# Attention-output normalisation and gate clamp moved from the vector engine to GpSimd, double-buffered `On`, and retimed feed-forward, row-sum and layer-norm slots

A Trainium2 kernel in raw Bass, reviewed for correctness before it was run.

## The reference

~~~python
import numpy as np
import jax
import jax.numpy as jnp
def _softmax(x, axis=-1):
    return jax.nn.softmax(x, axis=axis)
def _gelu(x):
    return jax.nn.gelu(x, approximate=True)
def _silu(x):
    return jax.nn.silu(x)
def _sigmoid(x):
    return jax.nn.sigmoid(x)
def _layernorm(x, axis=-1, eps=1e-05):
    m = jnp.mean(x, axis=axis, keepdims=True)
    v = jnp.var(x, axis=axis, keepdims=True)
    return (x - m) / jnp.sqrt(v + eps)
def _scatter_add(tgt, idx, src, axis=0):
    return tgt.at[idx].add(src)
def _segment_sum(src, seg, n):
    return jax.ops.segment_sum(src, seg, n)
kernel_name = 'mk_recurrent_d1_jaxref_r2_9a3359'
def setup_inputs(seed: int=0):
    np.random.seed(seed)
    _w = jnp.asarray
    def _L0_attn_setup():
        import jax, jax.numpy as jnp
        import numpy as np
        D_MODEL = 512
        N_HEADS = 16
        D_K = D_MODEL // N_HEADS
        WINDOW = 256
        NEG_INF = -1e+30
        key = jax.random.key(seed)
        ks = jax.random.split(key, 9)
        d = D_MODEL
        scale = 0.02
        return {'x': jax.random.normal(ks[0], (1, 1024, d), dtype=jnp.float32), 'Wq': jax.random.normal(ks[1], (d, d), dtype=jnp.float32) * scale, 'bq': jax.random.normal(ks[2], (d,), dtype=jnp.float32) * scale, 'Wk': jax.random.normal(ks[3], (d, d), dtype=jnp.float32) * scale, 'bk': jax.random.normal(ks[4], (d,), dtype=jnp.float32) * scale, 'Wv': jax.random.normal(ks[5], (d, d), dtype=jnp.float32) * scale, 'bv': jax.random.normal(ks[6], (d,), dtype=jnp.float32) * scale, 'Wo': jax.random.normal(ks[7], (d, d), dtype=jnp.float32) * scale, 'bo': jax.random.normal(ks[8], (d,), dtype=jnp.float32) * scale}
    _L0_attn_in = _L0_attn_setup()
    def _L0_ffn_setup():
        import jax, jax.numpy as jnp
        import numpy as np
        MAX_VAL = 100.0
        key = jax.random.key(seed)
        k1, k2, k3 = jax.random.split(key, 3)
        B, S, D_IN, D_OUT = (4, 4096, 512, 512)
        x = jax.random.normal(k1, (B, S, D_IN), dtype=jnp.float32)
        weights = jax.random.normal(k2, (D_OUT, D_IN), dtype=jnp.float32)
        scale = jnp.ones((D_OUT,), dtype=jnp.float32)
        bias = jax.random.normal(k3, (D_OUT,), dtype=jnp.float32)
        return {'x': x, 'weights': weights, 'scale': scale, 'bias': bias}
    _L0_ffn_in = _L0_ffn_setup()
    _d = {'L0_attn_x': _L0_attn_in['x'], 'L0_attn_Wq': _L0_attn_in['Wq'], 'L0_attn_bq': _L0_attn_in['bq'], 'L0_attn_Wk': _L0_attn_in['Wk'], 'L0_attn_bk': _L0_attn_in['bk'], 'L0_attn_Wv': _L0_attn_in['Wv'], 'L0_attn_bv': _L0_attn_in['bv'], 'L0_attn_Wo': _L0_attn_in['Wo'], 'L0_attn_bo': _L0_attn_in['bo'], 'L0_ffn_weights': _L0_ffn_in['weights'], 'L0_ffn_scale': _L0_ffn_in['scale'], 'L0_ffn_bias': _L0_ffn_in['bias']}
    _x0 = _d['L0_attn_x']
    _d['L0_attn_x'] = jax.random.normal(jax.random.fold_in(jax.random.key(seed), 1), (8, 1024, 512), dtype=_x0.dtype)
    del _x0
    return _d
def reference(L0_attn_x, L0_attn_Wq, L0_attn_bq, L0_attn_Wk, L0_attn_bk, L0_attn_Wv, L0_attn_bv, L0_attn_Wo, L0_attn_bo, L0_ffn_weights, L0_ffn_scale, L0_ffn_bias):
    def _L0_attn_ref(x, Wq, bq, Wk, bk, Wv, bv, Wo, bo):
        import jax, jax.numpy as jnp
        import numpy as np
        D_MODEL = 512
        N_HEADS = 16
        D_K = D_MODEL // N_HEADS
        WINDOW = 256
        NEG_INF = -1e+30
        B, L, D = x.shape
        H, dk, W = (N_HEADS, D_K, WINDOW)
        def proj(Wm, bm):
            y = jnp.einsum('bld,ed->ble', x, Wm) + bm
            return y.reshape(B, L, H, dk).transpose(0, 2, 1, 3)
        q = proj(Wq, bq)
        k = proj(Wk, bk)
        v = proj(Wv, bv)
        scores = jnp.einsum('bhid,bhjd->bhij', q, k) / jnp.sqrt(jnp.asarray(dk, x.dtype))
        if W < L:
            im = jnp.arange(L) % W
            tile_mask = im[:, None] >= im[None, :]
            scores = jnp.where(tile_mask, scores, NEG_INF)
        probs = jax.nn.softmax(scores, axis=-1)
        attn = jnp.einsum('bhij,bhjd->bhid', probs, v)
        out = attn.transpose(0, 2, 1, 3).reshape(B, L, D)
        out = jnp.einsum('bld,ed->ble', out, Wo) + bo
        return out
    def _L0_ffn_ref(x, weights, scale, bias):
        import jax, jax.numpy as jnp
        import numpy as np
        MAX_VAL = 100.0
        w = (weights >= 0.0).astype(x.dtype) * 2.0 - 1.0
        y = jnp.einsum('bsi,oi->bso', x, w)
        y = y * scale + bias
        y = jnp.clip(y, -MAX_VAL, MAX_VAL)
        return y
    x = L0_attn_x
    xn = _layernorm(x, axis=-1)
    s = _L0_attn_ref(xn, L0_attn_Wq, L0_attn_bq, L0_attn_Wk, L0_attn_bk, L0_attn_Wv, L0_attn_bv, L0_attn_Wo, L0_attn_bo)
    g = _silu(_L0_ffn_ref(xn, L0_ffn_weights, L0_ffn_scale, L0_ffn_bias))
    x = x + s * g
    return x
_drawn_inputs = setup_inputs
def setup_inputs(seed=0):
    import zlib
    import numpy as np
    out = dict(_drawn_inputs(seed))
    spreads = {'L0_ffn_scale': (1.0, 0.2)}
    factors = {'L0_attn_bq': 22.212, 'L0_attn_bk': 64.0, 'L0_ffn_bias': 3.253}
    for name, (base, spread) in spreads.items():
        noise = np.random.default_rng([zlib.crc32(name.encode()), seed]).standard_normal(out[name].shape)
        drawn = base * np.exp(spread * noise) if base else spread * noise
        out[name] = jnp.asarray(drawn.astype(out[name].dtype))
    for name, factor in factors.items():
        out[name] = (out[name] * factor).astype(out[name].dtype)
    return out
~~~

## The kernel before

This version passed the check below.

Parts that the change does not touch are left out, as marked.

~~~python
from contextlib import ExitStack
import numpy as np
import concourse.bass as bass
from concourse import mybir
P = 128
B, L, D = 8, 1024, 512
H, DK = 16, 32
NG = 4
NT = 8
NQS = 2
GN = B * NG
NU = GN * NQS
NTILE = B * NT
SW = 32.0
SQ = SW / (DK ** 0.5)
SS = 1.0 / (SW * SW)
EPS = 1e-5
MAXV = 100.0
BIGM = 32768.0
NPT = 8
NSLOT = 6
NXS = 6
NPS = 3
ALU = mybir.AluOpType
ACT = mybir.ActivationFunctionType
AX = mybir.AxisListType
# ... lines 27 to 29 left out
S_TILES, S_FIRST = [], {}
T_TILES, T_FIRST, T_LAST = [], {}, {}
for _n in range(NU):
    S_FIRST[_n] = len(S_TILES)
    for _qi in range(4):
        for _part in range(_n % NQS + 1):
            _w = 512 if _part < _n % NQS else (_qi + 1) * P
            _heads = max(h for h in (1, 2, 4) if h * _w <= 512)
            S_TILES += [(_n, _qi, _part, _w, range(j, j + _heads)) for j in range(0, 4, _heads)]
    for _kb in range(4 * (_n % NQS) + 4):
        _w = 512 - max(0, P * (_kb - 4 * (_n % NQS)))
        _heads = max(h for h in (1, 2, 4) if h * _w <= 512)
        T_FIRST[_n, _kb] = len(T_TILES)
        T_TILES += [(_n, _kb, _w, range(j, j + _heads)) for j in range(0, 4, _heads)]
        T_LAST[_n, _kb] = len(T_TILES) - 1
S_FIRST[NU] = len(S_TILES)
T_FIRST[NU, 0] = len(T_TILES)
RING = [i for i, (n, kb, w, hs) in enumerate(T_TILES) if kb > 0]
ADD_P = [i for i in RING if T_TILES[i][1] < 4 * (T_TILES[i][0] % NQS) + 2]
ADD_V = [i for i in RING if T_TILES[i][1] >= 4 * (T_TILES[i][0] % NQS) + 2]
RING_AT = {i: k for k, i in enumerate(RING)}
ADD_P_AT = {i: k for k, i in enumerate(ADD_P)}
ADD_V_AT = {i: k for k, i in enumerate(ADD_V)}
ADD_P_END = [sum(1 for i in ADD_P if T_TILES[i][0] <= n) for n in range(4)]
ADD_V_END = [sum(1 for i in ADD_V if T_TILES[i][0] <= n) for n in range(4)]
def adds_p(n):
    return ADD_P_END[n % 2] + ADD_P_END[1] * (n // 2)
def adds_v(n):
    return ADD_V_END[n % 2] + ADD_V_END[1] * (n // 2)
def units(n):
    return 12 * (n // 2) + 4 * (n % 2)
SL = len(T_TILES) // GN
def at_s(i):
    m = S_TILES[i][0]
    return SL * (m // 2 - 1) + (11 if m % 2 else 0) + i - S_FIRST[m]
def at_t(i):
    return i + 0.3
def at_pv(n, kb):
    return at_t(T_LAST[n, kb]) + 1.3
def wish(kind, a, b):
    if kind == "x":
        return (-84 if b < 4 else -72) + b if a == 0 else 4 * SL * a + (-80 + b if b < 4 else -64 + b)
    if kind == "qk":
        return (-76, -72, -60, -56)[b] if a == 0 else SL * (a - 2) + (6, 13, 21, 29)[b]
    if kind == "v":
        return -37 + 4.4 * b if a == 0 else 4 * SL * a - 74 + 8.5 * b
    if kind == "f":
        return 4 * SL * (a + 1) - 14 + 10.5 * b
    if kind == "o":
        return wish("f", a, b) + 7
    if kind == "b":
        return -20
    return at_t(T_FIRST[a + 1, 0]) + 5
LEN = {"x": 0.6, "qk": 3.45, "v": 3.45, "f": 2.3, "o": 3.7, "sm": 1.2, "b": 3.0}
PJ, PJ_ORDER, PJ_INDEX = {}, [], {}
_todo = sorted((wish(k, a, b), (k, a, b)) for k, na, nb in (
    ("x", B, NT), ("qk", GN, 4), ("v", B, NT), ("f", B, NT), ("o", B, NT), ("sm", NU, 1), ("b", 1, 1))
    for a in range(na) for b in range(nb))
_free = -999.0
while _todo:
    _now = max(_free, _todo[0][0])
    _pick = next((x for x in _todo[:24] if x[0] <= _now + 0.01 and x[1][0] == "sm"), _todo[0])
    _todo.remove(_pick)
    PJ[_pick[1]] = max(_now, _pick[0])
    PJ_INDEX[_pick[1]] = len(PJ_ORDER)
    PJ_ORDER.append(_pick[1])
    _free = PJ[_pick[1]] + LEN[_pick[1][0]]
def at(kind, a, b=0):
    return PJ[kind, a, b]
def past(kind, a, b=0):
    return PJ[kind, a, b] + LEN[kind]
def at_gate(i, k):
    first = past("f", *divmod(i, NT)) + 0.5
    return first + k / 4 * min(4.5, past("o", *divmod(i, NT)) + 0.3 - first)
def at_ln(hb):
    b, h = divmod(hb, 2)
    x0 = at("x", b, 4 * h)
    return (x0 - 10, x0 - 5) if b == 0 else (x0 - 14, x0 - 6) if h == 0 else (x0 - 9, x0 - 4)
def in_time(*strands):
    heads = [[next(s, None), s] for s in strands]
    while True:
        now = min((h[0] for h in heads if h[0] is not None), default=None)
        if now is None:
            return
        for h in heads:
            if h[0] == now:
                h[0] = next(h[1], None)
                break
class Line:
    def __init__(self, eng):
        self.eng, self.met = eng, {}
    def wait_ge(self, sem, value):
        if value > self.met.get(id(sem), 0):
            self.met[id(sem)] = value
            self.eng.wait_ge(sem, value)
def build(nc, x, wqT, wkT, wvT, woT, wfT, bqk_in, bvc_in, bo_in, fsc, fbi, idf, mqk, zrow, out):
    ctx = ExitStack()
    with ctx:
        def sb(name, shape, dt):
            return ctx.enter_context(nc.sbuf_tensor(name, shape, dt))
        def pb(name, shape, dt):
            return ctx.enter_context(nc.psum_tensor(name, shape, dt))
        def sm(name):
            return ctx.enter_context(nc.semaphore(name))
        Wh = {k: sb(f"wh_{k}", [P, 4, D], F16) for k in "qkvo"}
        Wl = {k: sb(f"wl_{k}", [P, 4, D], F16) for k in "qkvo"}
        Wf = sb("wf", [P, 4, D], F16)
        xTh = [sb(f"xTh{i}", [P, 4, L], F16) for i in range(2)]
        xTl = [sb(f"xTl{i}", [P, 4, L], F16) for i in range(2)]
        QK = [sb(f"QK{i}", [P, 2, 2, 4, 512], F16) for i in range(2)]
        sg = sb("sg", [P, 4, L], F16)
        V = sb("V", [P, NSLOT, NT, P], F32)
        acc = sb("acc", [P, 2, 4, 512], F32)
        PT = sb("PT", [P, NPT, 512], F32)
        Onh = sb("Onh", [P, NSLOT, L], F16)
        Onl = sb("Onl", [P, NSLOT, L], F16)
        xs = sb("xs", [P, NXS, D], F32)
        xr = [sb(f"xr{i}", [P, D], F32) for i in range(2)]
        Y = sb("Y", [P, D], F32)
        U = [sb(f"U{i}", [P, D], F32) for i in range(2)]
        On = sb("On", [P, 512], F32)
        R = sb("R", [P, 512], F32)
        fsb = sb("fsb", [P, D], F32)
        fbb = sb("fbb", [P, D], F32)
        identf = sb("identf", [P, P], F32)
        ones = sb("ones", [P, DK], F32)
        row32 = sb("row32", [P, P], F16)
        brow = sb("brow", [P, D], F16)
        bqk0 = sb("bqk0", [P, 2, NG], F32)
        bqk = sb("bqk", [P, 2, NG], F32)
        st6 = sb("st6", [P, 4, 6], F32)
        mv = sb("mv", [P, 4, 2], F32)
        rs = sb("rs", [P, 3, 4], F32)
        ab = sb("ab", [P, 2, 2, 4], F32)
        mx = sb("mx", [P, 2, 2, 16], F32)
        a16 = sb("a16", [P, 2, 32], F16)
        aT = sb("aT", [P, 2, 32], F16)
        rc = sb("rc", [P, 16], F32)
        bvc = U[0][:, :].rearrange("p (c k) -> p c k", c=4)
        bob = U[1]
        pS = [pb(f"pS{i}", [P, 512], F32) for i in range(NPS)]
        pT = [pb(f"pT{i}", [P, 512], F32) for i in range(2)]
        pO = pb("pO", [P, 512], F32)
        pJ = [pb(f"pJ{i}", [P, 512], F32) for i in range(2)]
        s_id, s_const = sm("s_id"), sm("s_const")
        s_w = {k: sm(f"s_w{k}") for k in "qkvfo"}
        s_x = [sm(f"s_x{i}") for i in range(NXS)]
        s_r = [sm(f"s_r{i}") for i in range(2)]
# ... lines 178 to 187 left out
        s_T, s_p, s_ap, s_av, s_pv = sm("s_T"), sm("s_p"), sm("s_ap"), sm("s_av"), sm("s_pv")
        s_or, s_rc, s_R, s_on, s_oh, s_ol = sm("s_or"), sm("s_rc"), sm("s_R"), sm("s_on"), sm("s_oh"), sm("s_ol")
        s_y2, s_y3, s_th, s_u, s_f = sm("s_y2"), sm("s_y3"), sm("s_th"), sm("s_u"), sm("s_f")
        x_view = x.rearrange("b (w t r) d -> b t w r d", w=4, t=NT)
        o_view = out.rearrange("b (w t r) d -> b t w r d", w=4, t=NT)
# ... lines 193 to 196 left out
        N_CONST = 16 * 7
        def placed(gn, half):
            return s_pl[half], 13 * 16 * (gn + 1)
        def v_parts(b):
            g = 0
            while g < NG:
                s = (NG * b + g) % NSLOT
                n = min(NG - g, NSLOT - s)
                yield g, s, n
                g += n
        def bank(kind, a, b=0):
            return pJ[PJ_INDEX[kind, a, b] % 2]
        def taken(kind, a, b):
            return {"x": (s_xl, NT * a + b + 1), "qk": (s_ql, 4 * a + b + 1), "v": (s_v, NT * a + b + 1),
                    "f": (s_y1, NT * a + b + 1), "o": (s_t1, NT * a + b + 1), "sm": (s_rt, a + 1),
                    "b": (s_br, 1)}[kind]
        def bank_free(kind, a, b=0):
            i = PJ_INDEX[kind, a, b]
            return taken(*PJ_ORDER[i - 2]) if i > 1 else (s_id, 16)
        block = ctx.enter_context(nc.Block())
        @block.tensor
        def _(e):
# ... lines 219 to 237 left out
            def project_qk():
                for gn in range(GN):
                    for o in range(4):
# ... lines 241 to 243 left out
                        key, d = "qk"[which], b % 2
                        cs = slice(half * 512, half * 512 + 512)
                        ln.wait_ge(s_wh, w_split[key])
                        ln.wait_ge(s_wl, w_split[key])
# ... lines 248 to 251 left out
                        for c in range(4):
                            wh, wl = Wh[key][:, c, g * P:(g + 1) * P], Wl[key][:, c, g * P:(g + 1) * P]
                            terms += [(wh, xTh[d][:, c, cs]), (wl, xTh[d][:, c, cs]), (wh, xTl[d][:, c, cs])]
                        yield from product("qk", gn, o, terms, s_qk)
            def project_v():
# ... lines 257 to 281 left out
            def project_o():
                for b in range(B):
                    for t in range(NT):
# ... lines 285 to 289 left out
                        ln.wait_ge(s_br, 3)
                        ln.wait_ge(s_oh, unit + 1)
                        ln.wait_ge(s_ol, unit + 1)
                        ln.wait_ge(*bank_free("o", b, t))
                        terms = [(row32[:, :], brow[:, :])]
# ... lines 295 to 316 left out
            def scores():
                for i, (m, qi, part, width, heads) in enumerate(S_TILES):
# ... lines 319 to 325 left out
                    for k, j in enumerate(heads):
                        base, wide = k * width, width if part < qs else width - P
                        if wide > 0:
                            ins = e.matmul(pS[i % NPS][:, base:base + wide], q4[0:96, j, qc], k4[0:96, j, 0:wide],
# ... lines 330 to 334 left out
            def scores_t():
                for i, (n, kb, width, heads) in enumerate(T_TILES):
                    yield at_t(i)
                    gn, qs = divmod(n, NQS)
                    slot = pT[i % 2]
# ... lines 340 to 354 left out
            def outputs():
                for n in range(NU):
                    gn, qs = divmod(n, NQS)
                    s, b, nkb = gn % NSLOT, gn // NG, 4 * qs + 4
                    for kb in range(nkb):
                        yield at_pv(n, kb)
                        first, last = T_FIRST[n, kb], T_LAST[n, kb]
                        width, heads = T_TILES[first][2], len(T_TILES[first][3])
                        ln.wait_ge(s_v, b * NT + kb + 1)
                        if kb == 0:
                            ln.wait_ge(s_or, n)
                        ln.wait_ge(s_p, last + 1)
                        for j in range(4):
                            i, k = first + j // heads, j % heads
                            probs = (acc[:, n % 2, j, :] if kb == 0 else
                                     PT[:, RING_AT[i] % NPT, k * width:k * width + width])
                            ins = e.matmul(pO[32 * j:32 * j + 32, 512 - width:512], V[:, s, kb, 32 * j:32 * j + 32],
                                           probs, start=kb == 0, stop=kb == nkb - 1)
                        ins.then_inc(s_pv, 1)
            in_time(scores(), scores_t(), outputs(), row_sums(), transpose_x(), project_qk(), project_v(),
                    project_f(), project_o(), project_bias())
        @block.scalar
        def _(e):
            ln = Line(e)
            def split_weights():
                for key in "qkvo":
                    for h in range(4):
                        yield {"q": -91, "k": -85, "v": -50, "o": -25}[key] + h
                        ln.wait_ge(s_w[key], 16)
                        e.activation(Wh[key][:, h, :], w_stage[key][:, h, :], ACT.Copy,
                                     scale=SQ if key == "q" else SW).then_inc(s_wh, 1)
            def layer_norm():
                for b in range(B):
# ... lines 388 to 395 left out
            def take_xt():
                for b in range(B):
                    for t in range(NT):
                        yield past("x", b, t) + 0.4
                        i = b * NT + t
                        if b > 1:
                            ln.wait_ge(s_fp, i - 2 * NT + 1)
                        ln.wait_ge(s_xt, i + 1)
                        e.activation(xTh[b % 2][:, :, t * P:(t + 1) * P],
                                     bank("x", b, t)[:, :].rearrange("p (c q) -> p c q", c=4),
                                     ACT.Copy).then_inc(s_xh, 1)
            def stage_qk():
                for gn in range(GN):
                    for o in range(4):
                        yield past("qk", gn, o) + 0.4
                        which, half = o % 2, o // 2
                        cs = slice(half * 512, half * 512 + 512)
                        ln.wait_ge(s_b, 2)
                        if gn > 0:
                            ln.wait_ge(*placed(gn - 1, half))
                        ln.wait_ge(s_qk, 4 * gn + o + 1)
                        e.activation(sg[:, 2 * which, cs], bank("qk", gn, o)[:, :], ACT.Identity,
                                     bias=bqk[:, which, gn % NG:gn % NG + 1]).then_inc(s_qh, 1)
            def store_v():
                for b in range(B):
                    for t in range(NT):
                        yield past("v", b, t) + 0.4
                        ln.wait_ge(s_vp, b * NT + t + 1)
                        for g, s, n in v_parts(b):
# ... lines 425 to 427 left out
                            ins = e.activation(V[:, s:s + n, t, :], bank("v", b, t)[:, g * P:(g + n) * P].rearrange(
                                "p (n q) -> p n q", n=n), ACT.Copy)
                        ins.then_inc(s_v, 1)
            def probabilities():
                for i, (n, kb, width, heads) in enumerate(T_TILES):
                    yield at_t(i) + 0.6
                    cols = width * len(heads)
                    ln.wait_ge(s_wl, 16)
                    ln.wait_ge(s_sg, 2)
                    ln.wait_ge(s_bp, 1)
                    if kb == 0:
                        to = acc[:, n % 2, heads[0], :]
                        ln.wait_ge(s_sm, n - 1)
                    else:
                        r = RING_AT[i]
                        to = PT[:, r % NPT, 0:cols]
                        if r >= NPT:
                            i0 = RING[r - NPT]
                            n0, kb0, _, _ = T_TILES[i0]
                            ln.wait_ge(s_pv, units(n0) + kb0 + 1)
                            if i0 in ADD_P_AT:
                                ln.wait_ge(s_ap, ADD_P_AT[i0] + 1)
                            else:
                                ln.wait_ge(s_av, ADD_V_AT[i0] + 1)
                    ln.wait_ge(s_T, i + 1)
                    e.activation(to, pT[i % 2][:, 0:cols], ACT.Exp, scale=SS).then_inc(s_p, 1)
            def take_outputs():
                for n in range(NU):
                    yield at_pv(n, 4 * (n % NQS) + 3) + 0.6
                    ln.wait_ge(s_oh, n)
                    ln.wait_ge(s_ol, n)
                    ln.wait_ge(s_pv, units(n + 1))
                    e.activation(On[:, :], pO[:, :], ACT.Copy).then_inc(s_or, 1)
            def high_outputs():
                for n in range(NU):
                    gn, qs = divmod(n, NQS)
                    s, cs = gn % NSLOT, slice(qs * 512, qs * 512 + 512)
                    yield past("sm", n) + 2.5
                    if gn >= NSLOT:
                        ln.wait_ge(s_op, (gn - NSLOT) // NG * NT + 4 * qs + 4)
                    ln.wait_ge(s_on, n + 1)
                    e.activation(Onh[:, s, cs], On[:, :], ACT.Copy).then_inc(s_oh, 1)
            def gates():
                for i in range(NTILE):
                    yield at_gate(i, 3)
                    ln.wait_ge(s_y3, i + 1)
                    ln.wait_ge(s_f, i - 1)
                    e.activation(U[i % 2][:, :], Y[:, :], ACT.Tanh, scale=0.5).then_inc(s_th, 1)
            in_time(probabilities(), take_outputs(), split_weights(), layer_norm(), take_xt(), stage_qk(), store_v(),
                    high_outputs(), gates())
        @block.vector
        def _(e):
            ln = Line(e)
            def constants():
                yield -110
                e.memset(ones[:, :], 1.0).then_inc(s_k, 1)
                e.memset(row32[:, :], SW).then_inc(s_k, 1)
                e.memset(a16[:, :, :], 0.0).then_inc(s_k, 1)
                yield -89
                ln.wait_ge(s_const, N_CONST)
                e.tensor_scalar(bqk[:, 0, :], bqk0[:, 0, :], SQ, None, ALU.mult).then_inc(s_b, 1)
                e.tensor_scalar(bqk[:, 1, :], bqk0[:, 1, :], SW, None, ALU.mult).then_inc(s_b, 1)
            def split_weights():
                for key in "qkvfo":
                    src = w_stage[key]
                    if key == "f":
                        yield -30
                        ln.wait_ge(s_w[key], 16)
                        e.tensor_scalar(src, src, 0.0, 2.0, ALU.is_ge, ALU.mult).then_inc(s_sg, 1)
                        ln.wait_ge(s_sg, 1)
                        e.tensor_scalar(Wf[:, :, :], src, -1.0, None, ALU.add).then_inc(s_sg, 1)
                        continue
                    for h in range(4):
                        yield {"q": -90, "k": -84, "v": -49, "o": -24}[key] + h
                        ln.wait_ge(s_wh, w_split[key] - 3 + h)
                        e.scalar_tensor_tensor(Wl[key][:, h, :], src[:, h, :], SQ if key == "q" else SW,
                                               Wh[key][:, h, :], ALU.mult, ALU.subtract).then_inc(s_wl, 1)
            def output_bias():
                yield past("b", 0) + 0.5
                ln.wait_ge(s_bp, 1)
                e.tensor_tensor(Y[:, :], bank("b", 0)[:, :], bob[:, :], ALU.add).then_inc(s_br, 1)
                ln.wait_ge(s_br, 1)
                e.tensor_scalar(brow[:, :], Y[:, :], SW, None, ALU.mult).then_inc(s_br, 1)
                ln.wait_ge(s_br, 2)
                e.scalar_tensor_tensor(brow[32:64, :], Y[32:64, :], SW, brow[32:64, :], ALU.mult,
                                       ALU.subtract).then_inc(s_br, 1)
            def layer_norm():
                v, y, z = (rs[:, k, :] for k in range(3))
                for hb in range(2 * B):
# ... lines 517 to 535 left out
                    ln.wait_ge(s_lv, n + 2)
                    e.tensor_scalar(y.bitcast(I32), z.bitcast(I32), -1.0, 1597463007.0, ALU.mult,
                                    ALU.add).then_inc(s_lv, 1)
                    n += 3
                    for _ in range(3):
                        ln.wait_ge(s_lv, n)
                        e.tensor_tensor(z, y, y, ALU.mult).then_inc(s_lv, 1)
                        ln.wait_ge(s_lv, n + 1)
                        e.tensor_tensor(z, z, v, ALU.mult).then_inc(s_lv, 1)
                        ln.wait_ge(s_lv, n + 2)
                        e.tensor_scalar(z, z, -0.5, 1.5, ALU.mult, ALU.add).then_inc(s_lv, 1)
                        ln.wait_ge(s_lv, n + 3)
                        e.tensor_tensor(y, y, z, ALU.mult).then_inc(s_lv, 1)
                        n += 4
                    ln.wait_ge(s_lv, n)
                    if hb > 1:
                        ln.wait_ge(s_ln, 4 * (hb - 1))
                    e.tensor_copy(ab[:, par, 0, :], y).then_inc(s_la, 1)
                    e.scalar_tensor_tensor(ab[:, par, 1, :], mv[:, :, 0], -1.0, y, ALU.mult,
                                           ALU.mult).then_inc(s_la, 1)
            def take_xt():
                for b in range(B):
                    for t in range(NT):
                        yield past("x", b, t) + 0.8
                        i, ts = b * NT + t, slice(t * P, (t + 1) * P)
                        ln.wait_ge(s_xh, i + 1)
                        e.tensor_tensor(xTl[b % 2][:, :, ts], bank("x", b, t)[:, :].rearrange("p (c q) -> p c q", c=4),
                                        xTh[b % 2][:, :, ts], ALU.subtract).then_inc(s_xl, 1)
            def stage_qk():
                for gn in range(GN):
                    for o in range(4):
                        yield past("qk", gn, o) + 0.8
                        which, half = o % 2, o // 2
                        cs = slice(half * 512, half * 512 + 512)
                        ln.wait_ge(s_qh, 4 * gn + o + 1)
                        e.scalar_tensor_tensor(sg[:, 2 * which + 1, cs], bank("qk", gn, o)[:, :],
                                               bqk[:, which, gn % NG:gn % NG + 1], sg[:, 2 * which, cs], ALU.add,
                                               ALU.subtract).then_inc(s_ql, 1)
            def maxima():
                for i, (m, qi, part, width, heads) in enumerate(S_TILES):
# ... lines 576 to 580 left out
                    e.tensor_reduce(
                        mx[:, par, part, :].rearrange("p (j q) -> p j q", q=4)[:, heads[0]:heads[-1] + 1, qi],
                        pS[i % NPS][:, 0:cols].rearrange("p (j k) -> p j k", j=len(heads)), AX.X,
                        ALU.max).then_inc(s_a, 1)
            def shifts():
                for m in range(NU):
# ... lines 587 to 590 left out
                    if m % NQS:
                        e.tensor_tensor(mx[:, par, 0, :], mx[:, par, 0, :], mx[:, par, 1, :],
                                        ALU.max).then_inc(s_am, 1)
                        ln.wait_ge(s_am, m // 2 + 1)
                    ln.wait_ge(s_aT, m - 1)
                    e.tensor_scalar(a16[:, par, 0:16], mx[:, par, 0, :], -SS, None, ALU.mult).then_inc(s_a16, 1)
                    ln.wait_ge(s_cd[par], 64 * (m // 2))
                    ln.wait_ge(s_a16, m + 1)
                    e.transpose(aT[:, par, :], a16[:, par, :]).then_inc(s_aT, 1)
            def additions():
                for k, i in enumerate(ADD_V):
                    n, kb, width, heads = T_TILES[i]
                    yield at_t(i) + 1.9
                    a = acc[:, n % 2, heads[0]:heads[-1] + 1, 512 - width:512]
                    ln.wait_ge(s_ap, adds_p(n))
                    ln.wait_ge(s_pv, units(n) + 1)
                    ln.wait_ge(s_av, k)
                    ln.wait_ge(s_p, i + 1)
                    e.tensor_tensor(a, a, PT[:, RING_AT[i] % NPT, 0:width * len(heads)].rearrange(
                        "p (j q) -> p j q", j=len(heads)), ALU.add).then_inc(s_av, 1)
            def normalise():
                for n in range(NU):
                    yield past("sm", n) + 0.5
                    ln.wait_ge(s_on, n)
                    ln.wait_ge(s_sm, n + 1)
                    e.transpose(R[:, :], bank("sm", n)[:, :]).then_inc(s_rt, 1)
                    ln.wait_ge(s_rt, n + 1)
                    e.reciprocal(rc[:, :], R[:, :].rearrange("p (a c) -> p a c", c=32)[:, :, 0]).then_inc(s_rc, 1)
                    yield past("sm", n) + 1.2
                    ln.wait_ge(s_rc, n + 1)
                    e.transpose(R[:, :].rearrange("p (a c) -> p a c", c=32), rc[:, :].rearrange(
                        "p (a c) -> p a c", c=1).broadcast_to([P, 16, 32])).then_inc(s_R, 1)
                    yield past("sm", n) + 1.9
                    ln.wait_ge(s_R, n + 1)
                    ln.wait_ge(s_or, n + 1)
                    e.tensor_tensor(On[:, :], On[:, :], R[:, :], ALU.mult).then_inc(s_on, 1)
            def gates():
                for i in range(NTILE):
                    b, t = divmod(i, NT)
                    yield at_gate(i, 0)
                    ln.wait_ge(s_const, N_CONST)
                    ln.wait_ge(s_br, 3)
                    ln.wait_ge(s_u, i)
                    ln.wait_ge(s_fp, i + 1)
                    e.tensor_tensor(Y[:, :], bank("f", b, t)[:, :], fsb[:, :], ALU.mult).then_inc(s_y1, 1)
                    yield at_gate(i, 2)
                    ln.wait_ge(s_y2, i + 1)
                    e.tensor_scalar(Y[:, :], Y[:, :], MAXV, -MAXV, ALU.min, ALU.max).then_inc(s_y3, 1)
                    yield at_gate(i, 4)
                    ln.wait_ge(s_th, i + 1)
                    e.scalar_tensor_tensor(U[i % 2][:, :], U[i % 2][:, :], 1.0, Y[:, :], ALU.add,
                                           ALU.mult).then_inc(s_u, 1)
            def results():
                for i in range(NTILE):
                    b, t = divmod(i, NT)
                    yield past("o", b, t) + 0.5
                    ln.wait_ge(s_u, i + 1)
                    ln.wait_ge(s_op, i + 1)
                    e.scalar_tensor_tensor(U[i % 2][:, :], bank("o", b, t)[:, :], 0.5 * SS, U[i % 2][:, :], ALU.mult,
                                           ALU.mult).then_inc(s_t1, 1)
            in_time(maxima(), shifts(), additions(), normalise(), constants(), split_weights(), output_bias(),
                    layer_norm(), take_xt(), stage_qk(), gates(), results())
        @block.gpsimd
        def _(e):
            ln = Line(e)
            def additions():
                for k, i in enumerate(ADD_P):
                    n, kb, width, heads = T_TILES[i]
                    yield at_t(i) + 1.7
                    a = acc[:, n % 2, heads[0]:heads[-1] + 1, 512 - width:512]
                    ln.wait_ge(s_pv, units(n) + 1)
                    ln.wait_ge(s_ap, k - 3)
                    ln.wait_ge(s_p, i + 1)
                    e.tensor_tensor(a, a, PT[:, RING_AT[i] % NPT, 0:width * len(heads)].rearrange(
                        "p (j q) -> p j q", j=len(heads)), ALU.add).then_inc(s_ap, 1)
            def low_outputs():
                for n in range(NU):
                    gn, qs = divmod(n, NQS)
                    s, cs = gn % NSLOT, slice(qs * 512, qs * 512 + 512)
                    yield past("sm", n) + 3
                    ln.wait_ge(s_oh, n + 1)
                    e.tensor_tensor(Onl[:, s, cs], On[:, :], Onh[:, s, cs], ALU.subtract).then_inc(s_ol, 1)
            def gates():
                for i in range(NTILE):
                    yield at_gate(i, 1)
                    ln.wait_ge(s_y1, i + 1)
                    e.tensor_tensor(Y[:, :], Y[:, :], fbb[:, :], ALU.add).then_inc(s_y2, 1)
            def results():
                for i in range(NTILE):
                    yield past("o", *divmod(i, NT)) + 1.2
                    ln.wait_ge(s_t1, i + 1)
                    ln.wait_ge(s_r[i % 2], 16 * (i // 2 + 1))
                    e.tensor_tensor(xr[i % 2][:, :], U[i % 2][:, :], xr[i % 2][:, :], ALU.add).then_inc(s_f, 1)
            in_time(additions(), low_outputs(), gates(), results())
        @block.sync
        def _(e):
            ln = Line(e)
            def load_x():
                for i in range(NTILE):
                    yield -119 + i if i < 4 else -100 + i if i < NXS else past("x", *divmod(i - NXS, NT)) + 0.5
                    ln.wait_ge(s_xt, i - NXS + 1)
                    e.dma_start(xs[:, i % NXS, :], x_view[i // NT, i % NT]).then_inc(s_x[i % NXS], 16)
            def load_weights():
                for key, when in (("q", -118.5), ("k", -114), ("v", -101), ("f", -70), ("o", -99)):
                    yield when
                    if key == "f":
                        ln.wait_ge(s_wl, 4)
                    e.dma_start(w_stage[key], wsrc[key]).then_inc(s_w[key], 16)
            def constants():
                yield -120
                e.dma_start(identf[:, :], idf).then_inc(s_id, 16)
                yield -113
                e.dma_start(bqk0[:, :, :], bqk_in).then_inc(s_const, 16)
                for i in range(2):
                    e.dma_start(QK[i][96:128, :, :, :, :], mqk).then_inc(s_const, 16)
                for t, v in ((fsb, fsc), (fbb, fbi)):
                    e.dma_start(t[:, :], v.rearrange("(a d) -> a d", a=1).broadcast_to([P, D])).then_inc(s_const, 16)
                e.dma_start(bvc[:, :, :], bvc_in).then_inc(s_const, 16)
                e.dma_start(bob[:, :], bo_in).then_inc(s_const, 16)
            def place_qk():
                for gn in range(GN):
                    for half in range(2):
                        free = (2 * (gn - 2) + 1, 4) if half == 0 else (2 * (gn - 1), 0)
                        when = past("qk", gn, 2 * half + 1) + 1.6
                        yield max(when, at_t(T_FIRST[free]) + 1) if gn > 1 else when
                        dst, cs = QK[gn % 2], slice(512 * half, 512 * half + 512)
                        ln.wait_ge(s_const, N_CONST)
                        if gn > 1:
                            ln.wait_ge(s_T, T_FIRST[free])
                        ln.wait_ge(s_qh, 4 * gn + 2 * half + 2)
                        ln.wait_ge(s_ql, 4 * gn + 2 * half + 2)
                        for r, parts in enumerate((slice(0, 3, 2), slice(1, 3), slice(0, 4, 3))):
                            for j in range(4):
                                e.dma_start(dst[32 * r:32 * r + 32, :, half, j, :],
                                            sg[32 * j:32 * j + 32, parts, cs]).then_inc(s_pl[half], 16)
                        e.dma_start(dst[96:97, 0, half, :, :], zrow).then_inc(s_pl[half], 16)
            def shift_rows():
# ... lines 728 to 734 left out
            def reload_x():
                for i in range(NTILE):
                    yield max(at("f", *divmod(i, NT)), past("o", *divmod(i - 2, NT)) + 3 if i > 1 else -99)
                    ln.wait_ge(s_o[i % 2], 16 * (i // 2))
                    e.dma_start(xr[i % 2][:, :], x_view[i // NT, i % NT]).then_inc(s_r[i % 2], 16)
            def results():
                for i in range(NTILE):
                    yield past("o", *divmod(i, NT)) + 2.5
                    ln.wait_ge(s_f, i + 1)
                    e.dma_start(o_view[i // NT, i % NT], xr[i % 2][:, :]).then_inc(s_o[i % 2], 16)
            in_time(constants(), load_x(), load_weights(), place_qk(), shift_rows(), reload_x(), results())
            e.wait_ge(s_o[0], 16 * NTILE // 2)
            e.wait_ge(s_o[1], 16 * NTILE // 2)
def kernel(L0_attn_x, L0_attn_Wq, L0_attn_bq, L0_attn_Wk, L0_attn_bk, L0_attn_Wv, L0_attn_bv, L0_attn_Wo,
# ... lines 749 to 751 left out
    def wt(w):
        return np.ascontiguousarray(np.asarray(w).T.reshape(4, P, D).transpose(1, 0, 2))
    r = np.arange(L) % 32
    c = np.arange(31)
# ... lines 756 to 777 left out
    for name, a in named.items():
        arrays[f"in_{name}"] = a
        args.append(nc.dram_tensor(f"in_{name}", a.shape, mybir.dt.from_np(a.dtype), kind="ExternalInput").ap())
    out = nc.dram_tensor("out_0", (B, L, D), F32, kind="ExternalOutput").ap()
    build(nc, *args, out)
    res = run_bass_kernel_spmd(nc, [arrays], core_ids=[0])
    return res.results[0]["out_0"]
~~~

## The change

The change takes work off the vector engine. The multiply of the attention output by the reciprocal row sums and the clamp of the gate input now run on GpSimd, next to the operations that already follow or precede them there. `On` becomes two buffers, so evacuating `pO` for one unit no longer waits for the previous unit's high and low halves. The row sums, the feed-forward products and the first half of each later layer norm are scheduled earlier to fill quieter stretches.

~~~diff
--- before.py
+++ after.py
@@ -73,14 +73,14 @@
         return (-76, -72, -60, -56)[b] if a == 0 else SL * (a - 2) + (6, 13, 21, 29)[b]
     if kind == "v":
         return -37 + 4.4 * b if a == 0 else 4 * SL * a - 74 + 8.5 * b
     if kind == "f":
-        return 4 * SL * (a + 1) - 14 + 10.5 * b
+        return 4 * SL * (a + 1) - 18 + 9.5 * b
     if kind == "o":
         return wish("f", a, b) + 7
     if kind == "b":
         return -20
-    return at_t(T_FIRST[a + 1, 0]) + 5
+    return at_t(T_FIRST[a + 1, 0]) + 4
 LEN = {"x": 0.6, "qk": 3.45, "v": 3.45, "f": 2.3, "o": 3.7, "sm": 1.2, "b": 3.0}
 PJ, PJ_ORDER, PJ_INDEX = {}, [], {}
 _todo = sorted((wish(k, a, b), (k, a, b)) for k, na, nb in (
     ("x", B, NT), ("qk", GN, 4), ("v", B, NT), ("f", B, NT), ("o", B, NT), ("sm", NU, 1), ("b", 1, 1))
@@ -103,9 +103,9 @@
     return first + k / 4 * min(4.5, past("o", *divmod(i, NT)) + 0.3 - first)
 def at_ln(hb):
     b, h = divmod(hb, 2)
     x0 = at("x", b, 4 * h)
-    return (x0 - 10, x0 - 5) if b == 0 else (x0 - 14, x0 - 6) if h == 0 else (x0 - 9, x0 - 4)
+    return (x0 - 10, x0 - 5) if b == 0 else (x0 - 98, x0 - 80) if h == 0 else (x0 - 9, x0 - 4)
 def in_time(*strands):
     heads = [[next(s, None), s] for s in strands]
     while True:
         now = min((h[0] for h in heads if h[0] is not None), default=None)
@@ -146,9 +146,9 @@
         xs = sb("xs", [P, NXS, D], F32)
         xr = [sb(f"xr{i}", [P, D], F32) for i in range(2)]
         Y = sb("Y", [P, D], F32)
         U = [sb(f"U{i}", [P, D], F32) for i in range(2)]
-        On = sb("On", [P, 512], F32)
+        On = [sb(f"On{i}", [P, 512], F32) for i in range(2)]
         R = sb("R", [P, 512], F32)
         fsb = sb("fsb", [P, D], F32)
         fbb = sb("fbb", [P, D], F32)
         identf = sb("identf", [P, P], F32)
@@ -453,21 +453,21 @@
                     e.activation(to, pT[i % 2][:, 0:cols], ACT.Exp, scale=SS).then_inc(s_p, 1)
             def take_outputs():
                 for n in range(NU):
                     yield at_pv(n, 4 * (n % NQS) + 3) + 0.6
-                    ln.wait_ge(s_oh, n)
-                    ln.wait_ge(s_ol, n)
+                    ln.wait_ge(s_oh, n - 1)
+                    ln.wait_ge(s_ol, n - 1)
                     ln.wait_ge(s_pv, units(n + 1))
-                    e.activation(On[:, :], pO[:, :], ACT.Copy).then_inc(s_or, 1)
+                    e.activation(On[n % 2][:, :], pO[:, :], ACT.Copy).then_inc(s_or, 1)
             def high_outputs():
                 for n in range(NU):
                     gn, qs = divmod(n, NQS)
                     s, cs = gn % NSLOT, slice(qs * 512, qs * 512 + 512)
-                    yield past("sm", n) + 2.5
+                    yield past("sm", n) + 3
                     if gn >= NSLOT:
                         ln.wait_ge(s_op, (gn - NSLOT) // NG * NT + 4 * qs + 4)
                     ln.wait_ge(s_on, n + 1)
-                    e.activation(Onh[:, s, cs], On[:, :], ACT.Copy).then_inc(s_oh, 1)
+                    e.activation(Onh[:, s, cs], On[n % 2][:, :], ACT.Copy).then_inc(s_oh, 1)
             def gates():
                 for i in range(NTILE):
                     yield at_gate(i, 3)
                     ln.wait_ge(s_y3, i + 1)
@@ -619,12 +619,8 @@
                     yield past("sm", n) + 1.2
                     ln.wait_ge(s_rc, n + 1)
                     e.transpose(R[:, :].rearrange("p (a c) -> p a c", c=32), rc[:, :].rearrange(
                         "p (a c) -> p a c", c=1).broadcast_to([P, 16, 32])).then_inc(s_R, 1)
-                    yield past("sm", n) + 1.9
-                    ln.wait_ge(s_R, n + 1)
-                    ln.wait_ge(s_or, n + 1)
-                    e.tensor_tensor(On[:, :], On[:, :], R[:, :], ALU.mult).then_inc(s_on, 1)
             def gates():
                 for i in range(NTILE):
                     b, t = divmod(i, NT)
                     yield at_gate(i, 0)
@@ -632,11 +628,8 @@
                     ln.wait_ge(s_br, 3)
                     ln.wait_ge(s_u, i)
                     ln.wait_ge(s_fp, i + 1)
                     e.tensor_tensor(Y[:, :], bank("f", b, t)[:, :], fsb[:, :], ALU.mult).then_inc(s_y1, 1)
-                    yield at_gate(i, 2)
-                    ln.wait_ge(s_y2, i + 1)
-                    e.tensor_scalar(Y[:, :], Y[:, :], MAXV, -MAXV, ALU.min, ALU.max).then_inc(s_y3, 1)
                     yield at_gate(i, 4)
                     ln.wait_ge(s_th, i + 1)
                     e.scalar_tensor_tensor(U[i % 2][:, :], U[i % 2][:, :], 1.0, Y[:, :], ALU.add,
                                            ALU.mult).then_inc(s_u, 1)
@@ -662,27 +655,33 @@
                     ln.wait_ge(s_ap, k - 3)
                     ln.wait_ge(s_p, i + 1)
                     e.tensor_tensor(a, a, PT[:, RING_AT[i] % NPT, 0:width * len(heads)].rearrange(
                         "p (j q) -> p j q", j=len(heads)), ALU.add).then_inc(s_ap, 1)
-            def low_outputs():
+            def normalise():
                 for n in range(NU):
                     gn, qs = divmod(n, NQS)
                     s, cs = gn % NSLOT, slice(qs * 512, qs * 512 + 512)
-                    yield past("sm", n) + 3
+                    yield past("sm", n) + 1.9
+                    ln.wait_ge(s_R, n + 1)
+                    ln.wait_ge(s_or, n + 1)
+                    e.tensor_tensor(On[n % 2][:, :], On[n % 2][:, :], R[:, :], ALU.mult).then_inc(s_on, 1)
+                    yield past("sm", n) + 4
                     ln.wait_ge(s_oh, n + 1)
-                    e.tensor_tensor(Onl[:, s, cs], On[:, :], Onh[:, s, cs], ALU.subtract).then_inc(s_ol, 1)
+                    e.tensor_tensor(Onl[:, s, cs], On[n % 2][:, :], Onh[:, s, cs], ALU.subtract).then_inc(s_ol, 1)
             def gates():
                 for i in range(NTILE):
                     yield at_gate(i, 1)
                     ln.wait_ge(s_y1, i + 1)
                     e.tensor_tensor(Y[:, :], Y[:, :], fbb[:, :], ALU.add).then_inc(s_y2, 1)
+                    ln.wait_ge(s_y2, i + 1)
+                    e.tensor_scalar(Y[:, :], Y[:, :], MAXV, -MAXV, ALU.min, ALU.max).then_inc(s_y3, 1)
             def results():
                 for i in range(NTILE):
                     yield past("o", *divmod(i, NT)) + 1.2
                     ln.wait_ge(s_t1, i + 1)
                     ln.wait_ge(s_r[i % 2], 16 * (i // 2 + 1))
                     e.tensor_tensor(xr[i % 2][:, :], U[i % 2][:, :], xr[i % 2][:, :], ALU.add).then_inc(s_f, 1)
-            in_time(additions(), low_outputs(), gates(), results())
+            in_time(additions(), normalise(), gates(), results())
         @block.sync
         def _(e):
             ln = Line(e)
             def load_x():
~~~

## The check

The check is the build for the chip, then a run in the instruction-level simulator with its race detector on. The run must end, and the outputs must be finite and agree with the reference within bounds. The ways it can end:

A. it passes
B. a data race: two accesses to the same memory (SBUF, PSUM or DRAM) that nothing orders, a PSUM bank conflict among them
C. a semaphore race: a wait that different increments can meet, or an increment or clear that is not ordered with a wait and can change what the wait sees
D. deadlock or hang: instructions wait on each other for ever, whether the build finds the cycle, the simulator stops, or the run times out
E. NaN or inf turns up in an output or on the way
F. wrong values: finite, but they differ from the reference by more than the check allows
G. a read of memory that was never written or still holds another tile's data, or an access out of bounds
H. the build refuses the kernel: no space, an operand or instruction that the hardware rules do not allow, or a check of the builder such as low-precision accumulation
I. the chip stops the program with an error

## The review, before the run

**`On`.** Scalar fills `On[n % 2]`, GpSimd scales it in place, Scalar reads it for `Onh`, and GpSimd reads it for `Onl`.
- Fill to scale is ordered by `ln.wait_ge(s_or, n + 1)`, scale to `Onh` by `s_on, n + 1`, and `Onh` to `Onl` by `s_oh, n + 1`.
- Refilling needs unit n-2 finished. `s_oh, n - 1` and `s_ol, n - 1` count exactly units 0..n-2. For n = 0 and 1 the values are -1 and 0, which `Line` skips; those are the first uses of the two buffers.
- Scalar waits on its own `s_oh`. `high_outputs(n-2)` is emitted near `T_FIRST[n-1]+8.5`, and `take_outputs(n)` near `T_FIRST[n+1]+1.2`, 38 tiles later in base. There is no self-wait.
- `pO` is still guarded by `s_or, n`.

**`R` and `rc`.** The vector engine rewrites `R` for unit n after `ln.wait_ge(s_on, n)`. That is now GpSimd's multiply n-1, the last reader of `R`. The multiply waited for `s_R, n`, so the older `rc` read is also finished before the next reciprocal.

**`Y` and `U`.** The chain is vector multiply (`s_y1`), GpSimd add (`s_y2`), GpSimd clamp, Scalar tanh (`s_y3`), vector combine (`s_th`), then the next vector write after `s_u, i`.
- The clamp waits on its own producer with `s_y2, i + 1`. Program order is therefore not relied upon for the GpSimd read-after-write.
- The vector engine sees the clamped `Y` through `s_y3` and `s_th`.

**`Onh`/`Onl` slots.** Scalar's `s_op` wait covers slot reuse, and GpSimd inherits it through `s_oh`. `s_on` and `s_y3` change producer, but each still has one producer and one increment per trip.

**Static order and deadlock.** `SL` is 11 + 27 = 38, so a batch spans 152 time units. The `pJ` load is about 145 of 152, so the queue was worked by hand.
- In batch-relative time, `sm` for unit 8a+6 starts near 130.4 and its low half is issued near 135.6. `o(a,0)` starts near 144.2.
- Unit 8a+7's low half is issued near 162.6, and `o(a,4)` starts near 184.4.
- The worst projection delay is roughly 12. Late `qk` halves are placed near 28.3 and 41, before the score starts at 38 and 49.
- Within a tile, `o(i-1)` still precedes `f(i)`, so tanh's wait `s_f, i - 1` has its producer earlier.
- GpSimd's multiply at `past("sm", n) + 1.9` follows vector's `+ 1.2`. Vector additions needing `s_ap` have their GpSimd producers earlier in GpSimd's stream.

**Layer norm at x0-98.** For batch b it falls near 152b-178 or slightly later. Tile 8b+3 is loaded after `x(b-1,5)`, near 152b-209. The previous half runs near 152b-220, and its `take_xt` items still fall between the two. Batch 1 starts near -26, after its loads near -66. The `ab` guard `s_ln, 4 * (hb - 1)` still counts the half two back.

**`xT` reuse.** `f(a,0)` moved to 152a+134, still after the last `qk` of the batch near 152a+74, so the `s_fp` guard still covers the other readers.

**Space, the place of least trust.** The visible tensors sum to about 220.7 KiB per partition before and 222.7 KiB now. The Trainium skill's SBUF page gives 224 KiB active, about 208 KiB after the descriptor scratch. The earlier version already exceeded 208, so the usual reservation cannot be in force in full. About 1.3 KiB remains below 224, but the allocation setting is not shown.

**Numerics.** The fp32 operations are the same, in the same order, on another engine. GpSimd touches only SBUF here. No PSUM operand moved to it.

Chances: A 0.74, B 0.05, C 0.02, D 0.07, E 0.01, F 0.02, G 0.01, H 0.07, I 0.01.

Forecast: A

## The result

The version passed the check.

## An earlier try

An earlier version of this change deadlocked:

~~~text
DeadlockException: Deadlock detected!
simulate(): machine quiescent with 30 timeline(s) still parked — deadlock:
  core 0 I-14527: parked on SemWait { wait: SyncWait { sync_type: semaphore, id: 159, ant_name: Some("s_oh"), wait_mode: sem_ge_imm, wait_value: Some(10), wait_reg: None }, receive_overhead_ns: 4 }
  core 0 I-19785: parked on SemWait { wait: SyncWait { sync_type: semaphore, id: 136, ant_name: Some("s_qh"), wait_mode: sem_ge_imm, wait_value: Some(29), wait_reg: None }, receive_overhead_ns: 7 }
  core 0 I-19787: parked on DeviceAcquire { device: Engine { engine: DVE, component: WAIT_STAGE }, role: OTHER, parts: DeviceParts { mask: 65535, mode: 0 } }
  core 0 I-19789: parked on DeviceAcquire { device: Engine { engine: DVE, component: WAIT_STAGE }, role: OTHER, parts: DeviceParts { mask: 65535, mode: 0 } }
  core 0 I-19791: parked on DeviceAcquire { device: Engine { engine: DVE, component: WAIT_STAGE }, role: OTHER, parts: DeviceParts { mask: 65535, mode: 0 } }
  core 0 I-19793: parked on DeviceAcquire { device: Engine { engine: DVE, component: WAIT_STAGE }, role: OTHER, parts: DeviceParts { mask: 65535, mode: 0 } }
[cut]
~~~

From that version to this one:

~~~diff
--- before.py
+++ after.py
@@ -73,19 +73,19 @@
         return (-76, -72, -60, -56)[b] if a == 0 else SL * (a - 2) + (6, 13, 21, 29)[b]
     if kind == "v":
         return -37 + 4.4 * b if a == 0 else 4 * SL * a - 74 + 8.5 * b
     if kind == "f":
         return 4 * SL * (a + 1) - 18 + 9.5 * b
     if kind == "o":
         return wish("f", a, b) + 7
     if kind == "b":
         return -20
-    return at_t(T_FIRST[a + 1, 0]) + 5
+    return at_t(T_FIRST[a + 1, 0]) + 4
 LEN = {"x": 0.6, "qk": 3.45, "v": 3.45, "f": 2.3, "o": 3.7, "sm": 1.2, "b": 3.0}
 PJ, PJ_ORDER, PJ_INDEX = {}, [], {}
 _todo = sorted((wish(k, a, b), (k, a, b)) for k, na, nb in (
     ("x", B, NT), ("qk", GN, 4), ("v", B, NT), ("f", B, NT), ("o", B, NT), ("sm", NU, 1), ("b", 1, 1))
     for a in range(na) for b in range(nb))
 _free = -999.0
 while _todo:
     _now = max(_free, _todo[0][0])
     _pick = next((x for x in _todo[:24] if x[0] <= _now + 0.01 and x[1][0] == "sm"), _todo[0])
@@ -141,19 +141,19 @@
         V = sb("V", [P, NSLOT, NT, P], F32)
         acc = sb("acc", [P, 2, 4, 512], F32)
         PT = sb("PT", [P, NPT, 512], F32)
         Onh = sb("Onh", [P, NSLOT, L], F16)
         Onl = sb("Onl", [P, NSLOT, L], F16)
         xs = sb("xs", [P, NXS, D], F32)
         xr = [sb(f"xr{i}", [P, D], F32) for i in range(2)]
         Y = sb("Y", [P, D], F32)
         U = [sb(f"U{i}", [P, D], F32) for i in range(2)]
-        On = sb("On", [P, 512], F32)
+        On = [sb(f"On{i}", [P, 512], F32) for i in range(2)]
         R = sb("R", [P, 512], F32)
         fsb = sb("fsb", [P, D], F32)
         fbb = sb("fbb", [P, D], F32)
         identf = sb("identf", [P, P], F32)
         ones = sb("ones", [P, DK], F32)
         row32 = sb("row32", [P, P], F16)
         brow = sb("brow", [P, D], F16)
         bqk0 = sb("bqk0", [P, 2, NG], F32)
         bqk = sb("bqk", [P, 2, NG], F32)
@@ -448,31 +448,31 @@
                             if i0 in ADD_P_AT:
                                 ln.wait_ge(s_ap, ADD_P_AT[i0] + 1)
                             else:
                                 ln.wait_ge(s_av, ADD_V_AT[i0] + 1)
                     ln.wait_ge(s_T, i + 1)
                     e.activation(to, pT[i % 2][:, 0:cols], ACT.Exp, scale=SS).then_inc(s_p, 1)
             def take_outputs():
                 for n in range(NU):
                     yield at_pv(n, 4 * (n % NQS) + 3) + 0.6
-                    ln.wait_ge(s_oh, n)
-                    ln.wait_ge(s_ol, n)
+                    ln.wait_ge(s_oh, n - 1)
+                    ln.wait_ge(s_ol, n - 1)
                     ln.wait_ge(s_pv, units(n + 1))
-                    e.activation(On[:, :], pO[:, :], ACT.Copy).then_inc(s_or, 1)
+                    e.activation(On[n % 2][:, :], pO[:, :], ACT.Copy).then_inc(s_or, 1)
             def high_outputs():
                 for n in range(NU):
                     gn, qs = divmod(n, NQS)
                     s, cs = gn % NSLOT, slice(qs * 512, qs * 512 + 512)
                     yield past("sm", n) + 3
                     if gn >= NSLOT:
                         ln.wait_ge(s_op, (gn - NSLOT) // NG * NT + 4 * qs + 4)
                     ln.wait_ge(s_on, n + 1)
-                    e.activation(Onh[:, s, cs], On[:, :], ACT.Copy).then_inc(s_oh, 1)
+                    e.activation(Onh[:, s, cs], On[n % 2][:, :], ACT.Copy).then_inc(s_oh, 1)
             def gates():
                 for i in range(NTILE):
                     yield at_gate(i, 3)
                     ln.wait_ge(s_y3, i + 1)
                     ln.wait_ge(s_f, i - 1)
                     e.activation(U[i % 2][:, :], Y[:, :], ACT.Tanh, scale=0.5).then_inc(s_th, 1)
             in_time(probabilities(), take_outputs(), split_weights(), layer_norm(), take_xt(), stage_qk(), store_v(),
                     high_outputs(), gates())
         @block.vector
@@ -657,22 +657,22 @@
                     e.tensor_tensor(a, a, PT[:, RING_AT[i] % NPT, 0:width * len(heads)].rearrange(
                         "p (j q) -> p j q", j=len(heads)), ALU.add).then_inc(s_ap, 1)
             def normalise():
                 for n in range(NU):
                     gn, qs = divmod(n, NQS)
                     s, cs = gn % NSLOT, slice(qs * 512, qs * 512 + 512)
                     yield past("sm", n) + 1.9
                     ln.wait_ge(s_R, n + 1)
                     ln.wait_ge(s_or, n + 1)
-                    e.tensor_tensor(On[:, :], On[:, :], R[:, :], ALU.mult).then_inc(s_on, 1)
+                    e.tensor_tensor(On[n % 2][:, :], On[n % 2][:, :], R[:, :], ALU.mult).then_inc(s_on, 1)
                     yield past("sm", n) + 4
                     ln.wait_ge(s_oh, n + 1)
-                    e.tensor_tensor(Onl[:, s, cs], On[:, :], Onh[:, s, cs], ALU.subtract).then_inc(s_ol, 1)
+                    e.tensor_tensor(Onl[:, s, cs], On[n % 2][:, :], Onh[:, s, cs], ALU.subtract).then_inc(s_ol, 1)
             def gates():
                 for i in range(NTILE):
                     yield at_gate(i, 1)
                     ln.wait_ge(s_y1, i + 1)
                     e.tensor_tensor(Y[:, :], Y[:, :], fbb[:, :], ALU.add).then_inc(s_y2, 1)
                     ln.wait_ge(s_y2, i + 1)
                     e.tensor_scalar(Y[:, :], Y[:, :], MAXV, -MAXV, ALU.min, ALU.max).then_inc(s_y3, 1)
             def results():
                 for i in range(NTILE):
~~~

## Why

**What the earlier try decides.** It had one `On`, and `take_outputs` waited on `s_oh, n`. The dump shows a wait for `s_oh` to reach 10 and a vector wait for `s_qh` to reach 29. The projection queue, worked by hand from `wish`, `LEN` and the pick loop, gives that point.

- `T_FIRST[10, 0]` is 190, so `take_outputs(10)` is placed at 200.3 + 1.3 + 0.6 = 202.2 in Scalar's stream.
- In the earlier try `sm(9)` was wished at 195.3. `o(0,5)` held the queue from 194.35 to 198.05, so `sm(9)` ended at 199.25.
- `high_outputs(9)`, at `past("sm", n) + 3`, then falls at 202.25.

On Scalar the waiter `take_outputs(10)` therefore comes 0.05 before the holder `high_outputs(9)`, whose increment is the tenth of `s_oh`. Scalar waits for its own later instruction. `s_qh` 29 is gn 7, o 0. That `stage_qk` trip falls near 205.4, behind the stuck wait, so the vector engine waits for Scalar. The dump is cut and names no engine for the `s_oh` wait. GpSimd's wait for unit 9 has the same value and needs the same increment.

**Why this version holds there.** `ln.wait_ge(s_oh, n - 1)` and `On[n % 2]` move the need back to `high_outputs(n-2)`. The distance on Scalar is 38 - 7.3 = 30.7 units, less the delay of `sm`. For n = 10 the holder is `high_outputs(8)`, near 172.3, against 202.2. For n = 11 it is `high_outputs(9)`, near 201.85, against 229.2. The wish of +4 alone would put `high_outputs(9)` only 0.35 ahead of `take_outputs(10)` (by hand, not run).

**Reuse of `On`.** Waits for n - 1 cover units 0 to n-2, which include every previous user of that buffer. A looser n - 2 would leave the reads of that buffer by `Onh` and `Onl` of unit n-2 outside the counts that guard the fill of unit n. Two buffers with the old `s_oh, n` would keep the self-wait under the earlier wish of +5, and under +4 would leave only the 0.35 above at n = 10. Neither was run.

**`R`.** The vector engine rewrites it after `ln.wait_ge(s_on, n)`. `s_on` now comes from GpSimd's multiply, the last reader of `R`, so the moved producer keeps the guard true. The multiply waits for `s_R, n + 1` and `s_or, n + 1`. `take_outputs(n)` is placed at least 3.1 units before `sm(n)`, so its producer comes earlier in planned time.

**`Y`.** The clamp now follows the bias add on the same engine, with `ln.wait_ge(s_y2, i + 1)` between them. Dropping that wait as redundant would leave a same-engine read after write with no semaphore between the two (not run). Tanh waits for `s_y3`, and the vector combine waits for `s_th`.

**Output projection.** `o(0,0)` starts near 144.3, and the low half of unit 6 is planned near 135.65. `o(0,4)` starts near 184.5, and the low half of unit 7 near 162.65.

**Layer norm.** For batch 1 the first half starts near -26, after its loads near -66 and after the previous half near -78. Parts of that strand are left out, so the pass carries the rest.

**Not settled.** No run separates the double buffer from the earlier `sm`, and none isolates the moved clamp or the layer-norm shift. The times above are hand-worked.

## On a chip

The review's hand sum of about 222.7 KiB per partition exceeds the roughly 208 KiB that the Trainium skill's SBUF page leaves after the DMA-descriptor scratch; the DMAs in the code shown all go through `sync`, but no run on a chip shows whether that scratch is free. That GpSimd's fp32 multiply and clamp round exactly as the vector engine's do on silicon rests on nothing shown.

## The review in hindsight

The forecast was right. The deciding step was the `On` trace: the waits for `n - 1` were counted against units 0..n-2, then `high_outputs(n-2)` and `take_outputs(n)` were placed in Scalar's own stream, ending in "There is no self-wait." That is the pair on which the earlier try stopped, one unit closer.

Two small remarks remain. "38 tiles later in base" compares the two `T_FIRST` indices; the distance in planned time, from the offsets quoted in the same sentence, is 30.7 less the projection delay. The conclusion stands. Also, "Space, the place of least trust" named a risk that did not come true, since the build found room; the chances gave H and D 0.07 each, and the static order of `take_outputs` against `high_outputs` is what had failed in the earlier try. Working `sm(9)` through the queue for the single-buffer case would have shown how thin that order was.

## What to carry to other kernels

When each engine's program order comes from planned times, place every wait and its producer as numbers in that order, including the delay added by a shared queue. A wait for a semaphore value that cannot be reached without an increment the same engine makes later in its own stream never ends, and a margin below the longest queue item can vanish on some trips and not on others. A second buffer with its wait loosened by exactly one trip moves the need back by one trip (here 27 units of planned time for even n and 11 for odd n, before queue delays); when a producer moves to another engine, recheck that its semaphore still stands for the last reader.
